# A change to a kernel

A Trainium2 kernel in raw Bass. Each change is traced through the code before it is run; then its result is given, and at the end why.

## The inputs

The reference program's inputs, by name, type and shape:

~~~text
x: float32 [4, 1024, 256]
ctx_1024: float32 [4, 77, 256]
_lenS2: int32 [4]
L0_attn_ln_w: float32 [256]
L0_attn_ln_b: float32 [256]
L0_attn_Wq: float32 [256, 256]
L0_attn_Wk: float32 [256, 256]
L0_attn_Wv: float32 [256, 512]
L0_attn_conv_q: float32 [256, 4]
L0_attn_conv_k: float32 [256, 4]
L0_attn_conv_v: float32 [512, 4]
L0_attn_Wb: float32 [256, 4]
L0_attn_Wa: float32 [256, 4]
L0_attn_A_log: float32 [4]
L0_attn_dt_bias: float32 [4]
L0_attn_Wg: float32 [256, 512]
L0_attn_norm_w: float32 [128]
L0_attn_Wo: float32 [512, 256]
L0_xattn_Wq: float32 [256, 1024]
L0_xattn_Wk: float32 [256, 1024]
L0_xattn_Wv: float32 [256, 1024]
L0_xattn_Wo: float32 [1024, 256]
L0_xattn_q_norm_w: float32 [64]
L0_xattn_k_norm_w: float32 [64]
L0_ffn_router_w: float32 [8, 256]
L0_ffn_gate_w: float32 [8, 256, 512]
L0_ffn_gate_b: float32 [8, 512]
L0_ffn_up_w: float32 [8, 256, 512]
L0_ffn_up_b: float32 [8, 512]
L0_ffn_down_w: float32 [8, 512, 256]
L0_ffn_down_b: float32 [8, 256]
~~~

## The kernel

This version passes the check below. Parts that the changes do not touch are left out, as marked.

~~~python
from contextlib import ExitStack, contextmanager
import numpy as np
import concourse.bass as bass
from concourse import mybir
P = 128
F32 = mybir.dt.float32
I32 = mybir.dt.int32
ALU = mybir.AluOpType
ACT = mybir.ActivationFunctionType
AX_X = mybir.AxisListType.X
BATCH, SEQ, D = 4, 1024, 256
KD = D // P
TILES = BATCH * SEQ // P
BLK = 4
BT = BLK * P
BLOCKS = TILES // BLK
H, HK, HV, TAPS = 4, 64, 128, 4
DK, DV = H * HK, H * HV
QKV = 2 * DK + DV
CHUNKS = SEQ // P
EPS = 1e-5
NORM_EPS = 1e-6
G_BETA, G_CUM, G_END, G_NEG, G_ALL = 0, H, 2 * H, 3 * H, 4 * H
GATES = 4 * H + 2
# ... lines 25 to 31 stand in the diff
FT = (TILES * P * 2) // P + NE - 1
REGION = TILES + 1
C_ID, C_LE, C_GT, C_GE, C_ONE = 0, P, 2 * P, 3 * P, 4 * P
HP = P // 2
C_LEV = 5 * P
# ... lines 37 to 46 left out
def constants():
# ... lines 48 to 56 left out
        at = C_LEV + n * HP // 2
        c[:, at:at + HP // 2] = (r // (2 * s) == k[:, :HP // 2] // s) & (r % (2 * s) >= s)
    one, other = np.arange(256) // 16, np.arange(256) % 16
# ... lines 60 to 80 left out
def project_stage(nc, a, s):
    with ExitStack() as ctx:
        sb = lambda n, shape: ctx.enter_context(nc.sbuf_tensor(n, shape, F32))
        bank = lambda n: ctx.enter_context(nc.psum_tensor(n, [P, 512], F32))
# ... lines 85 to 148 left out
        ss_done = sem("ss_done")
# ... lines 150 to 173 left out
        def _(sp):
            sp.dma_start(xin[0][:], x_v[0]).then_inc(x_in[0], 16)
            sp.dma_start(con[:], a["consts"]).then_inc(weights_in, 16)
            for k, w in enumerate((a["L0_attn_Wq"], a["L0_attn_Wk"], a["L0_attn_Wv"])):
                lo = (0, DK, 2 * DK)[k]
# ... lines 179 to 184 left out
            for k, w in enumerate((a["L0_attn_conv_q"], a["L0_attn_conv_k"], a["L0_attn_conv_v"])):
                lo, n = (0, DK // P, 2 * DK // P)[k], w.shape[0] // P
# ... lines 187 to 191 left out
            for k, w in enumerate((a["L0_attn_A_log"], a["L0_attn_dt_bias"])):
                sp.dma_start(head_row[:, k, :],
                             w.rearrange("(a h) -> a h", a=1).broadcast_to([P, H])).then_inc(weights_in, 16)
# ... lines 195 to 218 left out
        def _(pool):
# ... lines 220 to 222 left out
            with pool.Fori(0, BLOCKS // 2) as i:
                for b in range(2):
                    n = i * 2 + b
                    for k in range(2):
                        pool.wait_ge(tok_taken[0], n * (NCT // 2) + k + 1)
                        pool.wait_ge(tok_taken[1], n * (NCT // 2) + k + 1)
                        pool.wait_ge(ss_done, n)
# ... lines 230 to 307 left out
        def _(act):
# ... lines 309 to 315 left out
            def x_out(n, b):
                act.wait_ge(xT_done, n + 1)
                for c in range(KD):
                    nc.scalar.activation(xnT[b][:, c, :], ps_x[c][:], ACT.Identity,
                                         bias=ln_wb[:, 1, c:c + 1],
                                         scale=ln_wb[:, 0, c:c + 1]).then_inc(xnT_done, 1)
# ... lines 322 to 324 left out
            with act.Fori(0, BLOCKS // 2) as i:
                for b in range(2):
# ... lines 327 to 334 left out
                    def take_tokens(m):
# ... lines 336 to 338 left out
                        nc.scalar.activation(tok[b][:, :, m * P:(m + 1) * P],
                                             ps_t[m % 2][:].rearrange("p (t c) -> p t c", t=BLK),
                                             ACT.Copy).then_inc(tok_taken[m % 2], 1)
                    for j in range(NCT + 4):
                        if j < NCT:
# ... lines 344 to 346 left out
                            nc.scalar.activation(conv_y[j % 4][:], ps_j[j % 2][:], ACT.Copy,
                                                 scale=taps[:, j, TAPS - 1:TAPS]).then_inc(proj_taken[j % 2], 1)
# ... lines 349 to 359 left out
                        if j == NCT + 1:
                            block_sd(n + 2)
                            act.wait_ge(ss_done, n + 1)
# ... lines 363 to 366 left out
            nc.scalar.activation(sm[:, 2], sm[:, 1], ACT.Exp, scale=-1.0).then_inc(exps_done, 1)
# ... lines 368 to 372 left out
            sums = ps_ba[:, 0:3 * P].rearrange("p (k t h) -> p k t h", k=3, h=H)
            nc.scalar.activation(sm[:, 5], sums[:, 0], ACT.Exp).then_inc(cum_exp, 1)
            nc.scalar.activation(gb[:, :, G_CUM:G_CUM + H], sums[:, 0], ACT.Exp).then_inc(sums_exp, 1)
            nc.scalar.activation(sm[:, 1], sums[:, 1], ACT.Exp).then_inc(sums_exp, 1)
            for r in range(2):
                half = slice(r * HK, (r + 1) * HK)
# ... lines 379 to 382 left out
            nc.scalar.activation(aT[:], ps_g[:, 0:P], ACT.Copy).then_inc(step_sb, 1)
            act.wait_ge(step_sb, 1)
            nc.scalar.activation(aT[:, 0:1], aT[:, 0:1], ACT.Copy, scale=0.0).then_inc(aT_done, 1)
            act.wait_ge(cum_turned, 1)
            nc.scalar.activation(cT[:], ps_g[:, P:2 * P], ACT.Copy).then_inc(cT_done, 1)
        @block.vector
        def _(dve):
# ... lines 390 to 402 left out
            def normalise(n, b):
                dve.wait_ge(sd_done, n + 1)
                nc.vector.reciprocal(rstd[:], rstd[:]).then_inc(rstd_done, 1)
# ... lines 406 to 410 left out
            def logits_out(n):
# ... lines 412 to 414 left out
                nc.vector.tensor_copy(kept, logit if isinstance(n, int) else logit.unsqueeze(1)).then_inc(ba_sb, 1)
            def gates_out():
# ... lines 417 to 429 left out
                nc.vector.reciprocal(gb[:, :, G_BETA:G_BETA + H], sm[:, 0]).then_inc(beta_done, 1)
# ... lines 431 to 452 left out
            with dve.Fori(0, BLOCKS // 2) as i:
                for b in range(2):
# ... lines 455 to 470 left out
                    nc.vector.tensor_reduce(ss[:], sq[:].rearrange("p t (h d) -> p t h d", d=HK), AX_X,
                                            ALU.add).then_inc(ss_done, 1)
                    dve.wait_ge(norm_sd, n + 1)
                    nc.vector.reciprocal(rn[:], rn[:]).then_inc(norm_r, 1)
# ... lines 475 to 480 left out
def delta_stage(nc, a, s):
    with ExitStack() as ctx:
        sb = lambda n, shape: ctx.enter_context(nc.sbuf_tensor(n, shape, F32))
        sem = ctx.enter_context(stage_semaphores(nc))
        G, R, HALF = range(BATCH), range(2), range(2)
        per = lambda n, shape: [sb(f"{n}{b}", shape) for b in G]
# ... lines 487 to 498 left out
        NB, LANE = P // B0, B0 * B0
# ... lines 500 to 520 left out
        S = per("S", [P, 2, HV])
# ... lines 522 to 551 left out
        half = lambda k: slice(HP * k, HP * k + HP)
        at = lambda c, b: c * BATCH + b + 1
        LEVS, SLOTS = (4, 5), 16
# ... lines 555 to 564 left out
        def run(new, ready, tail, after=None, rest=None):
# ... lines 566 to 581 left out
        def _(sp):
# ... lines 583 to 602 left out
            def diagonals_out(c, par):
                sp.wait_ge(pk_done, at(c, BATCH - 1))
# ... lines 605 to 611 left out
            def inverses_out(c):
# ... lines 613 to 618 left out
                for k, t, out in ((1, XT16, t_out), (0, X16, u_out)):
                    for n in range(NB):
                        part, lo = slice(n * B0, (n + 1) * B0), n % (NB // 2) * B0
                        sp.dma_start(image[k, part, :, lo:lo + B0].rearrange("r u c -> u r c"),
                                     t[part, 0:LANE].rearrange("u (r c) -> u r c", r=B0)).then_inc(out, 16)
            def inverses_in(c):
                if c:
                    sp.wait_ge(z6_done, at(c - 1, BATCH - 1))
                sp.wait_ge(t_out, (c + 1) * NB * 16)
                sp.dma_start(T_all[:], image[1]).then_inc(t_in, 16)
                if c:
                    sp.wait_ge(y6_done, at(c - 1, BATCH - 1))
# ... lines 631 to 665 left out
        def _(pool):
            nc.gpsimd.memset(eps[:], EPS).then_inc(set_up, 1)
            for t in (U_all, T_all):
                nc.gpsimd.memset(t[:], 0.0).then_inc(set_up, 1)
            for b in G:
                nc.gpsimd.memset(S[b][:], 0.0).then_inc(set_up, 1)
                for k in R:
                    nc.gpsimd.memset(UF[k][b][:], 0.0).then_inc(set_up, 1)
            def diagonal(c, b):
                pool.wait_ge(qk_in[b], c * 80 + 80)
                if c:
                    pool.wait_ge(pq_done, at(c, b) - BATCH)
                nc.gpsimd.tensor_tensor(
# ... lines 679 to 681 left out
                    ident.unsqueeze(1).unsqueeze(1).broadcast_to([P, 2, 2, P]), ALU.mult).then_inc(diag_done, 1)
            def decayed(c, b, par):
# ... lines 684 to 686 left out
                nc.gpsimd.tensor_tensor(qkgT[par][b][:].rearrange("p (w t) j -> p w t j", w=2),
                                        qkT[b][:].rearrange("p (w t) j -> p w t j", w=2),
                                        grow[b][:].unsqueeze(1).broadcast_to([P, 2, 2, P]), ALU.mult).then_inc(qkg_done, 1)
# ... lines 690 to 719 left out
        def _(pe):
            pe.wait_ge(weights_in, 32)
            pe.wait_ge(set_up, 3 + 3 * BATCH)
            def products(c, w, free, crossed, done):
                def round_of(pair, k):
                    for t in range(2):
                        for b, r in ((pair[0], k), (pair[1], 1 - k)):
                            rows = half(r)
# ... lines 728 to 752 left out
            def ready(f, c, par):
# ... lines 754 to 789 left out
                if f in X_AT:
                    lev, some = X_AT[f]
                    for b in some:
                        pe.wait_ge(y_sb, lat(c, lev, b))
                        for k in range(H):
                            for r in HALF:
                                lo = 4 * HP + k * HP if lev < LEVS[-1] else k * P + r * HP
# ... lines 797 to 877 left out
        def _(act):
            act.wait_ge(weights_in, 32)
            act.wait_ge(set_up, 3 + 3 * BATCH)
            def new(f, c, par):
                if f in (1, 2):
                    for b in (FIRST, SECOND)[f - 1]:
# ... lines 884 to 886 left out
                        nc.scalar.activation(flat(qkT[b]), M[b][:], ACT.Copy).then_inc(qkT_sb, 1)
            def ready(f, c, par):
                if f in X_AT:
                    lev, some = X_AT[f]
                    for b in some:
                        act.wait_ge(x_done, lat(c, lev, b))
                        if lev < LEVS[-1]:
                            nc.scalar.activation(flat(U[b]), M[b][:, 4 * HP:8 * HP], ACT.Copy).then_inc(x_sb, 1)
# ... lines 895 to 900 left out
                if f in Y6_AT:
                    for b in Y6_AT[f]:
                        act.wait_ge(y6_done, at(c, b))
                        nc.scalar.activation(UF[par][b][0:HP, :, HP:P],
                                             M[b][0:HP, 0:4 * HP].rearrange("p (k j) -> p k j", k=H), ACT.Copy,
                                             scale=-1.0).then_inc(u12_sb, 1)
            def updates_out(c, b):
                act.wait_ge(u_done, at(c, b))
                nc.scalar.activation(flat(u[b]), A[b % 2], ACT.Copy).then_inc(u_sb, 1)
# ... lines 910 to 920 left out
            def gated_out(c, b):
                act.wait_ge(ogT_done, at(c, b))
                nc.scalar.activation(flat(ogT[b]), A[b % 2], ACT.Copy, scale=norm_w[:, 0:1]).then_inc(ogT_sb, 1)
# ... lines 924 to 926 left out
            def normed(c, b):
                act.wait_ge(sh_done, at(c, b))
                nc.scalar.activation(x1t[b][:], x1t[b][:], ACT.Identity, bias=shift[b][:, 0:1],
                                     scale=rstd[b][:, 0:1]).then_inc(x1_done, 1)
# ... lines 931 to 943 left out
        def _(dve):
# ... lines 945 to 970 left out
            def each(v, m, left, right):
                shape = [P, m, m, m]
                for q in range(B0 // (2 * m)):
                    last = nc.vector.tensor_tensor(
# ... lines 975 to 1050 left out
            def gated(c, b):
                dve.wait_ge(rs_sd, at(c, b))
                nc.vector.reciprocal(ssum[b][:], ssum[b][:]).then_inc(rs_done, 1)
# ... lines 1054 to 1072 left out
            def norm_terms(c, b):
                dve.wait_ge(sd_done, at(c, b))
                nc.vector.reciprocal(rstd[b][:], rstd[b][:]).then_inc(r_done, 1)
# ... lines 1076 to 1083 left out
                if f == 7:
                    residual(c, b)
                if f == 9:
                    norm_terms(c, b)
            def after(f, c, par, b):
# ... lines 1089 to 1094 stand in the diff
        bank = lambda n: ctx.enter_context(nc.psum_tensor(n, [P, 512], F32))
        sem = ctx.enter_context(stage_semaphores(nc))
        XJ = XW // P
        G = range(BATCH)
        per = lambda n, shape: [sb(f"{n}{b}", shape) for b in G]
        con = s["con"]
        w_k = sb("xw_k", [P, KD, XW])
        w_v = sb("xw_v", [P, KD, XW])
        w_o = sb("xw_o", [P, XJ, D])
        nw = sb("xnw", [P, 2])
        eps = sb("eps3", [P, 1])
        cx = sb("cx", [P, BATCH, D])
        cxT = sb("cxT", [P, KD, BATCH, CTX])
        k_sb = per("k_sb", [P, XW])
        k_sq = sb("k_sq", [P, XW])
# ... lines 1110 to 1116 stand in the diff
        madd = sb("madd3", [P, BATCH, CTX])
        blank = sb("blank3", [P, NE * REGION, ENT])
        ps_c = [bank(f"ps_c{h}") for h in range(2)]
        ps_k = [bank(f"ps_k{h}") for h in range(2)]
        ps_v = [bank(f"ps_v{h}") for h in range(2)]
        ps_kT = [bank(f"ps_kT{h}") for h in range(2)]
        (ctx_in, weights_in, wv_in, set_up, nw_done, cxT_done, cxT_sb, k_done, vT_done, k_out, sq_done, ss_done,
         sd_done, r_done, rm_done, len_done, valid_done, m_half, madd_done, k_scaled, kT_done, kT_sb, vT_sb,
         vw_done, vw_low, vw_high, stored, blank_set) = [
            sem(f"c_{n}") for n in
            ("ctx_in weights_in wv_in set_up nw_done cxT_done cxT_sb k_done vT_done k_out sq_done ss_done sd_done "
# ... lines 1128 to 1130 left out
        PAIRS = XJ // 2
# ... lines 1132 to 1134 left out
        def _(sp):
            sp.dma_start(cx[0:CTX], a["ctx_1024"].rearrange("b p d -> p b d")).then_inc(ctx_in, 16)
            sp.dma_start(w_k[:], a["L0_xattn_Wk"].rearrange("(k p) n -> p k n", p=P)).then_inc(weights_in, 16)
            sp.dma_start(ctx_len[:], a["_lenS2"].rearrange("(a b) -> a b", a=1).broadcast_to([P, BATCH])
                         ).then_inc(weights_in, 16)
            for k, w in enumerate((a["L0_xattn_q_norm_w"], a["L0_xattn_k_norm_w"])):
                for r in range(2):
                    sp.dma_start(nw[r * XD:(r + 1) * XD, k:k + 1], w.rearrange("(p a) -> p a", a=1)
# ... lines 1143 to 1149 left out
            for b in G:
                sp.wait_ge(kT_sb, 2 * b + 2)
                sp.dma_start(s["kT"][b], kT[b][:]).then_inc(stored, 16)
                sp.wait_ge(vw_low, PAIRS * (b + 1))
                sp.wait_ge(vw_high, PAIRS * (b + 1))
                sp.dma_start(s["vw"][b].rearrange("(h k) d -> k h d", k=CTX), vw[b][0:CTX]).then_inc(stored, 16)
            sp.wait_ge(stored, 16 * (2 + 2 * BATCH))
# ... lines 1157 to 1164 stand in the diff
                                    float(2 * TILES * P), None, ALU.add).then_inc(blank_set, 1)
            nc.gpsimd.tensor_scalar(blank[:, :, 2], con[:, C_COL:C_COL + 1].broadcast_to([P, NE * REGION]), 0.0, None,
                                    ALU.add).then_inc(blank_set, 1)
        @block.tensor
        def _(pe):
            pe.wait_ge(ctx_in, 16)
            for b in G:
                for c in range(KD):
                    lo = ((b % 2) * KD + c) * P
                    mm = pe.transpose(ps_c[b // 2][:, lo:lo + CTX], cx[0:CTX, b, c * P:(c + 1) * P],
# ... lines 1175 to 1194 left out
            def values_out(b, m):
# ... lines 1196 to 1199 left out
                for k in range(2):
                    j = 2 * m + k
                    for r in range(2):
                        mm = pe.matmul(vw_banks(b, m)[r][0:CTX, k * D:(k + 1) * D],
                                       vT[r * XD:(r + 1) * XD, j, b, :], w_o[r * XD:(r + 1) * XD, j, :],
                                       start=True, stop=True)
                mm.then_inc(vw_done, 1)
            for b in G:
# ... lines 1208 to 1217 left out
                values(2 * b + 1)
            pe.wait_ge(vT_sb, XJ)
            for b in G:
                keys_turned(b)
                for m in range(PAIRS):
# ... lines 1223 to 1229 stand in the diff
                nc.scalar.activation(cxT[:, :, 2 * h:2 * h + 2].rearrange("p c b j -> p b c j"),
                                     ps_c[h][:].rearrange("p (b c j) -> p b c j", b=2, c=KD)[:, :, :, 0:CTX],
                                     ACT.Copy).then_inc(cxT_sb, 1)
            for b in G:
                act.wait_ge(k_done, b + 1)
                for h in range(2):
                    nc.scalar.activation(k_sb[b][0:CTX, h * 512:(h + 1) * 512], ps_k[h][0:CTX, :], ACT.Copy
                                         ).then_inc(k_out, 1)
                act.wait_ge(k_out, 2 * b + 2)
                if b:
                    act.wait_ge(ss_done, b)
                nc.scalar.activation(k_sq[0:CTX, :], k_sb[b][0:CTX, :], ACT.Square).then_inc(sq_done, 1)
            for b in G:
                act.wait_ge(ss_done, b + 1)
                nc.scalar.activation(ss[b][0:CTX, :], ss[b][0:CTX, :], ACT.Sqrt, bias=eps[0:CTX, 0:1], scale=1.0 / XD
                                     ).then_inc(sd_done, 1)
# ... lines 1246 to 1260 stand in the diff
        def _(dve):
            dve.wait_ge(weights_in, 16 * 6)
            nc.vector.tensor_tensor(nw[:, 0:1], nw[:, 0:1], nw[:, 1:2], ALU.mult).then_inc(nw_done, 1)
            nc.vector.tensor_scalar(len_f[:], ctx_len[:], 1.0, None, ALU.mult).then_inc(len_done, 1)
            dve.wait_ge(len_done, 1)
            nc.vector.tensor_tensor(valid[:], con[:, C_COL:C_COL + 1].broadcast_to([P, BATCH]), len_f[:], ALU.is_lt
                                    ).then_inc(valid_done, 1)
            for b in G:
                nc.vector.tensor_scalar(madd[:, b], con[:, C_IOTA:C_IOTA + CTX], len_f[:, b:b + 1], None, ALU.is_lt
                                        ).then_inc(m_half, 1)
            dve.wait_ge(m_half, BATCH)
            nc.vector.tensor_scalar(madd[:], madd[:], -1.0, 1e30, ALU.add, ALU.mult).then_inc(madd_done, 1)
            dve.wait_ge(valid_done, 1)
            def scaled(b):
                dve.wait_ge(sd_done, b + 1)
                nc.vector.reciprocal(ss[b][0:CTX, :], ss[b][0:CTX, :]).then_inc(r_done, 1)
# ... lines 1277 to 1280 left out
                v = k_sb[b][0:CTX, :].rearrange("p (h d) -> p h d", d=XD)
                nc.vector.tensor_tensor(v, v, ss[b][0:CTX, :].unsqueeze(2).broadcast_to([CTX, XH, XD]), ALU.mult
                                        ).then_inc(k_scaled, 1)
            for b in G:
                for j in (2 * b, 2 * b + 1):
                    dve.wait_ge(vT_done, j + 1)
                    nc.vector.tensor_copy(vT[:, j].rearrange("p b k -> p (b k)"), ps_v[j % 2][:, 0:BATCH * CTX]
                                          ).then_inc(vT_sb, 1)
                dve.wait_ge(sq_done, b + 1)
                nc.vector.tensor_reduce(ss[b][0:CTX, :], k_sq[0:CTX, :].rearrange("p (h d) -> p h d", d=XD), AX_X,
                                        ALU.add).then_inc(ss_done, 1)
            for b in G:
# ... lines 1293 to 1299 stand in the diff
    with ExitStack() as ctx:
        sb = lambda n, shape: ctx.enter_context(nc.sbuf_tensor(n, shape, F32))
        bank = lambda n: ctx.enter_context(nc.psum_tensor(n, [P, 512], F32))
        sem = ctx.enter_context(stage_semaphores(nc))
        T, R = range(BLK), range(2)
# ... lines 1305 to 1311 stand in the diff
        x2_v = s["x2"].rearrange("(n t) p d -> n p t d", t=BLK)
        con = s["con"]
        late, last = s["late"][:], s["last"][:]
        QN, XN, WN, VN = XJ * BT, KD * BT, KD * XW, KCH * D
        w_q = last[:, QN:QN + WN].rearrange("p (c n) -> p c n", c=KD)
        w_r = sb("w_r", [P, KD, NE])
# ... lines 1318 to 1324 stand in the diff
        qT = [r[:, 0:QN].rearrange("p (j t) -> p j t", j=XJ) for r in (late, last)]
        q2 = late[:, QN:2 * QN].rearrange("p (j t) -> p j t", j=XJ)
        ss = sb("ss4", [P, BT])
        rq = sb("rq", [P, BLK, XH])
        sc = two("sc", [P, KEYS])
        mx = two("mx", [P, XH])
        den = two("den", [P, XH])
        aT = two("aT", [P, KCH, P])
# ... lines 1333 to 1351 left out
        of = sb("of4", [P, FT, NE])
# ... lines 1353 to 1355 left out
        mv = sb("mv4", [P, BLK, 2])
        rstd = sb("rstd4", [P, BLK])
        shift = sb("shift4", [P, BLK])
        S = [bank(f"xS{k}") for k in range(3)]
# ... lines 1360 to 1377 stand in the diff
        def rows(c):
            return min(P, KEYS - c * P)
        @block.sync
        def _(sp):
            sp.dma_start(xq, x1_v[0]).then_inc(xq_in, 16)
            sp.dma_start(w_q, a["L0_xattn_Wq"].rearrange("(k p) n -> p k n", p=P)).then_inc(wq_in, 16)
            def load_kv(b):
                k = b % 2
                sp.dma_start(kT[k][:], s["kT"][b]).then_inc(kv_in, 16)
                sp.dma_start(madd[k][:], s["madd"][b]).then_inc(kv_in, 16)
                sp.dma_start(vw[k][:, 0:KCH - 1, :], s["vw"][b, 0:(KCH - 1) * P].rearrange("(c p) d -> p c d", p=P)
                             ).then_inc(kv_in, 16)
                sp.dma_start(vw[k][0:rows(KCH - 1), KCH - 1, :], s["vw"][b, (KCH - 1) * P:KEYS]).then_inc(kv_in, 16)
# ... lines 1391 to 1399 left out
            for n in range(BLOCKS):
# ... lines 1401 to 1406 left out
                if n % 2 == 0 and n // 2 + 1 < BATCH:
# ... lines 1408 to 1410 left out
                if n:
                    store_x2(n - 1)
                if 1 <= n <= 4:
                    load_experts_early(sp, a, s, (2 * n - 2, 2 * n - 1))
# ... lines 1415 to 1421 stand in the diff
        @block.gpsimd
        def _(pool):
            nc.gpsimd.memset(eps[:, 0:1], EPS).then_inc(set_up, 1)
            nc.gpsimd.memset(eps[:, 1:2], XD * EPS).then_inc(set_up, 1)
            nc.gpsimd.memset(ent[:], 0.0).then_inc(set_up, 1)
            nc.gpsimd.memset(ids[:], 0.0).then_inc(set_up, 1)
            pool.wait_ge(set_up, 4)
            nc.gpsimd.memset(ent[:, :, 0, 3], 1.0).then_inc(set_up, 1)
            for t in T:
                for k in R:
                    nc.gpsimd.tensor_scalar(ids[:, t, k, 1:2], con[:, C_COL:C_COL + 1],
                                            float((k * TILES + t) * P), None, ALU.add).then_inc(set_up, 1)
                nc.gpsimd.tensor_scalar(ids[:, t, :, 2], con[:, C_COL:C_COL + 1].broadcast_to([P, 2]), float(t * P), None,
                                        ALU.add).then_inc(set_up, 1)
            for e in range(NE):
                nc.gpsimd.memset(cum[:, BLK, e:e + 1], float(e * REGION * P)).then_inc(set_up, 1)
            nc.gpsimd.tensor_scalar(k128[:], con[:, C_IOTA:C_IOTA + TILES], float(P), None, ALU.mult).then_inc(set_up, 1)
# ... lines 1439 to 1445 left out
            def add_mask(g):
# ... lines 1447 to 1449 left out
                pool.wait_ge(sc_taken, 3 * g + 3)
                nc.gpsimd.tensor_tensor(v, v, madd[b % 2][:].unsqueeze(1).broadcast_to([P, XH, CTX]), ALU.add
                                        ).then_inc(masked, 1)
            def normed(g):
                v = heads(sc[g % 2][:])
# ... lines 1455 to 1457 left out
            for n in range(BLOCKS):
                for t in T:
                    g = n * BLK + t
                    normed(g)
                    if g + 1 < TILE_N:
# ... lines 1463 to 1467 left out
            pool.wait_ge(list_out, 16 * BLOCKS * BLK * 2)
        @block.tensor
        def _(pe):
            def x1_turned(m):
# ... lines 1472 to 1478 stand in the diff
                mm.then_inc(x1T_done, 1)
            def queries(m, j):
                if j == 0:
                    pe.wait_ge(x1T_sb, m * KD + KD)
                if m or j:
                    pe.wait_ge(q_sb, m * XJ + j)
# ... lines 1485 to 1487 left out
            def square_sums(m):
                pe.wait_ge(q2_done, m * XJ + XJ)
                if m >= 2:
                    pe.wait_ge(x2T_sb, (m - 1) * 2)
                for j in range(XJ):
# ... lines 1493 to 1495 left out
                mm.then_inc(ss_done, 1)
            def sums_turned(m):
                pe.wait_ge(ss_sb, m + 1)
                for t in T:
                    mm = pe.transpose(X[:, t * P:(t + 1) * P], ss[:, t * P:(t + 1) * P], ident)
                mm.then_inc(ssT_done, 1)
            def scores(g, rider=None):
                n, t = g // BLK, g % BLK
                b = n // 2
# ... lines 1505 to 1520 stand in the diff
                    pe.wait_ge(scaled, g + 1)
                if u >= 2:
                    pe.wait_ge(tr_taken, u - 1)
                for c in range(*TR_C[k]):
                    i = c - TR_C[k][0]
                    mm = pe.transpose(TB[u % 2][0:rows(c), i * P:(i + 1) * P], sc[g % 2][:, c * P:c * P + rows(c)], ident)
                mm.then_inc(tr_done, 1)
            def attended(g):
# ... lines 1529 to 1532 left out
                for c in range(KCH):
                    mm = pe.matmul(O[:, (g % 2) * D:(g % 2 + 1) * D], aT[g % 2][0:rows(c), c, :],
                                   vw[b % 2][0:rows(c), c, :], start=c == 0, stop=c == KCH - 1)
# ... lines 1536 to 1574 left out
            for n in range(BLOCKS):
                for t in T:
# ... lines 1577 to 1593 left out
                    if g + 2 < TILE_N:
                        rider = None
                        if t == 2 and n:
                            rider = lambda to, m=n - 1: logits(m, to)
                        if t == 0 and n >= 2:
                            rider = lambda to, m=n - 2: counts(m, to)
# ... lines 1600 to 1621 left out
        def _(act):
            def x1_out(m):
                act.wait_ge(x1T_done, m + 1)
                for c in range(KD):
                    nc.scalar.activation(x1T[:, c, :], (Q, X)[c][:], ACT.Copy).then_inc(x1T_sb, 1)
            def query_out(m, j):
                act.wait_ge(q_done, m * XJ + j + 1)
                nc.scalar.activation(qT[m % 2][:, j, :], Q[:], ACT.Copy).then_inc(q_sb, 1)
                if m:
                    act.wait_ge(ss_done, m)
                act.wait_ge(q_sb, m * XJ + j + 1)
                nc.scalar.activation(q2[:, j, :], qT[m % 2][:, j, :], ACT.Square).then_inc(q2_done, 1)
            def sums_out(m):
                act.wait_ge(ss_done, m + 1)
                if m:
                    act.wait_ge(ssT_done, m)
                nc.scalar.activation(ss[:], X[:], ACT.Sqrt, bias=eps[:, 1:2]).then_inc(ss_sb, 1)
            def exponentials(g):
                act.wait_ge(sub_done, g + 1)
                nc.scalar.activation(sc[g % 2][:], sc[g % 2][:], ACT.Exp).then_inc(exp_done, 1)
            def weights_out(g, k):
# ... lines 1643 to 1646 left out
                lo, hi = TR_C[k]
                if k < 2:
                    nc.scalar.activation(aT[g % 2][:, lo:hi, :], TB[u % 2][:].rearrange("p (c j) -> p c j", j=P),
                                         ACT.Copy).then_inc(tr_taken, 1)
# ... lines 1651 to 1658 left out
            def x2_norm(n):
                act.wait_ge(sh_done, n + 1)
                for t in T:
                    z = nc.scalar.activation(x2t[:, t, :], x2t[:, t, :], ACT.Identity, bias=shift[:, t:t + 1],
                                             scale=rstd[:, t:t + 1])
                z.then_inc(x2_done, 1)
            def x2_out_of_psum(n, k):
                act.wait_ge(x2T_done, n * 2 + k + 1)
                nc.scalar.activation(x2T[:, 2 * k:2 * k + 2], X[:].rearrange("p (t c j) -> p t c j", c=KD, j=P),
                                     ACT.Copy).then_inc(x2T_sb, 1)
# ... lines 1669 to 1671 left out
            act.wait_ge(set_up, 2)
# ... lines 1673 to 1721 left out
        def _(dve):
# ... lines 1723 to 1735 left out
            def top_two(m):
# ... lines 1737 to 1740 left out
                one = pr[:].unsqueeze(3).broadcast_to([P, BLK, NE, NE])
# ... lines 1742 to 1757 left out
            def entries(m):
                dve.wait_ge(counted, m + 1)
                if m == 0:
                    dve.wait_ge(set_up, SET_UP)
# ... lines 1762 to 1779 left out
            def tile_list():
                link(V.tensor_tensor(ct[:], cum[:, BLK], con[:, C_REG:C_REG + NE], ALU.subtract))
                link(V.tensor_tensor(many[:], ct[:].unsqueeze(2).broadcast_to([P, NE, TILES]),
                                     k128[:].unsqueeze(1).broadcast_to([P, NE, TILES]), ALU.is_gt))
                link(V.tensor_reduce(nt[:], many[:], AX_X, ALU.add))
                link(V.tensor_tensor_scan(ct[:], con[:, C_ONE:C_ONE + NE], nt[:], 0.0, ALU.mult, ALU.add))
                link(V.tensor_tensor(of[:], con[:, C_IOTA:C_IOTA + FT].unsqueeze(2).broadcast_to([P, FT, NE]),
                                     ct[:].unsqueeze(1).broadcast_to([P, FT, NE]), ALU.is_ge))
                link(V.tensor_reduce(off[:], of[:], AX_X, ALU.add))
                link(V.tensor_tensor(of[:], of[:], nt[:].unsqueeze(1).broadcast_to([P, FT, NE]), ALU.mult))
# ... lines 1790 to 1794 left out
                V.tensor_copy(s["tile_r"][:], skip[:]).then_inc(listed, 1)
                V.tensor_copy(s["tile_e"][:], off[:]).then_inc(listed, 1)
            def rq_out(m):
                dve.wait_ge(ssT_done, m + 1)
# ... lines 1799 to 1822 stand in the diff
                dve.wait_ge(masked, g + 1)
                nc.vector.tensor_reduce(mx[g % 2][:], v, AX_X, ALU.max).then_inc(mx_done, 1)
                dve.wait_ge(mx_done, g + 1)
                nc.vector.tensor_tensor(v, v, over_keys(mx[g % 2][:]), ALU.subtract).then_inc(sub_done, 1)
            def sums(g):
                dve.wait_ge(exp_done, g + 1)
                if g >= 2:
                    dve.wait_ge(scaled, g - 1)
                nc.vector.tensor_reduce(den[g % 2][:], heads(sc[g % 2][:]), AX_X, ALU.add).then_inc(sum_done, 1)
                dve.wait_ge(sum_done, g + 1)
                nc.vector.reciprocal(den[g % 2][:], den[g % 2][:]).then_inc(den_done, 1)
# ... lines 1834 to 1853 left out
            def norm_terms(n):
                dve.wait_ge(sd_done, n + 1)
                nc.vector.reciprocal(rstd[:], rstd[:]).then_inc(r_done, 1)
# ... lines 1857 to 1864 left out
            for n in range(BLOCKS):
                for t in T:
# ... lines 1867 to 1880 left out
                    if g + 2 < TILE_N:
                        rider = None
                        if t == 2 and n:
                            rider = lambda frm, m=n - 1: logits_out(m, frm)
                        if t == 0 and n >= 2:
                            rider = lambda frm, m=n - 2: counts_out(m, frm)
# ... lines 1887 to 1917 left out
def load_experts_late(eng, a, s):
# ... lines 1919 to 1921 left out
    eng.dma_start(s["b_d"], a["L0_ffn_down_b"].unsqueeze(0).broadcast_to([P, NE, D])).then_inc(s["late_in"], 16)
# ... lines 1923 to 1926 left out
def expert_stage(nc, a, s):
    with ExitStack() as ctx:
        sb = lambda n, shape, dt=F32: ctx.enter_context(nc.sbuf_tensor(n, shape, dt))
        bank = lambda n: ctx.enter_context(nc.psum_tensor(n, [P, 512], F32))
        sem = ctx.enter_context(stage_semaphores(nc))
        R, Q, W = range(4), range(2), range(8)
# ... lines 1933 to 1935 left out
        rows = [sb(f"rows6_{q}", [P, ENT]) for q in W]
# ... lines 1937 to 1960 left out
        def _(sp):
            for j in range(FT):
# ... lines 1963 to 1966 left out
                sp.dma_start(rows[q][:], lists[bass.ds(r, 1)].rearrange("n p c -> (n p) c")).then_inc(rows_in[q], 16)
# ... lines 1968 to 2081 left out
        def _(dve):
            def indices(j):
# ... lines 2084 to 2087 left out
                nc.vector.tensor_copy(idx[q][:], rows[q][:, 1:3]).then_inc(idx_done, 1)
# ... lines 2089 to 2127 left out
def final_stage(nc, a, s, out):
    with ExitStack() as ctx:
# ... lines 2130 to 2141 left out
        set_up, st_done, mv_done, sd_done, r_done, sh_done, z_sum, z_done, z_out = [
            sem(f"f_{n}") for n in "set_up st_done mv_done sd_done r_done sh_done z_sum z_done z_out".split()]
# ... lines 2144 to 2155 left out
        def _(pool):
            nc.gpsimd.memset(eps[:], EPS).then_inc(set_up, 1)
        @block.scalar
        def _(act):
            act.wait_ge(set_up, 1)
            def finish(n):
                act.wait_ge(sh_done, n + 1)
                for t in T:
                    last = nc.scalar.activation(z[n][:, t, :], z[n][:, t, :], ACT.Identity, bias=shift[n][:, t:t + 1],
                                                scale=rstd[n][:, t:t + 1])
# ... lines 2166 to 2175 left out
        def _(dve):
            def norm_terms(n):
                dve.wait_ge(sd_done, n + 1)
                nc.vector.reciprocal(rstd[n][:], rstd[n][:]).then_inc(r_done, 1)
# ... lines 2180 to 2195 left out
def build(nc, a, out):
    dram = lambda n, shape: nc.dram_tensor(n, shape, F32, kind="Internal").ap()
    s = {
        "qkvg": dram("qkvg", [TILES, P, QKV + DV]),
        "gb": dram("gb", [TILES, P, GATES]),
        "step": dram("step", [TILES * H, P]),
        "cum": dram("cum", [TILES * H, P]),
# ... lines 2203 to 2209 stand in the diff
        "y": dram("y", [2 * TILES + 1, P, D]),
        "list": dram("list", [NE * REGION * P, ENT]),
    }
    with ExitStack() as kept, stage_semaphores(nc) as sem:
        sb = lambda n, shape, dt=F32: kept.enter_context(nc.sbuf_tensor(n, shape, dt))
# ... lines 2215 to 2220 left out
        with ExitStack() as experts:
# ... lines 2222 to 2226 left out
            s["last"] = ex("last", [P, XW // P * BT + KD * XW + (XH * CTX + P - 1) // P * D])
# ... lines 2228 to 2251 left out
~~~

## The check

Each version is built for the chip and then run in the instruction-level simulator with its race detector on. The run must end, and the outputs must be finite and agree with the reference within bounds. A version can fail by a data race, a semaphore race, a deadlock, NaN or inf, wrong values, a read of memory that it has not written, or a refusal by the build. The simulator fills memory that was never written with NaN and refuses most reads of bytes that still belong to an earlier tile.

## Change 1, to the kernel above

~~~diff
--- before.py
+++ after.py
@@ -25,7 +25,7 @@
 DECAY_FLOOR = -200.0
 XH, XD, CTX = 16, 64, 77
 XW = XH * XD
-KC = CTX + CTX % 2
+X_RUN = 6
 NE, FF = 8, 512
 FK = FF // P
 ENT = 4
@@ -1089,6 +1089,9 @@
                 if f == 3:
                     gated(c, b)
             run(new, ready, tail, after, rest)
+def slots(j, r, n=1):
+    lo = r * X_RUN + j if j < X_RUN else 2 * X_RUN + r * (XW // P - X_RUN) + j - X_RUN
+    return slice(lo, lo + n)
 def context_stage(nc, a, s):
     with ExitStack() as ctx:
         sb = lambda n, shape: ctx.enter_context(nc.sbuf_tensor(n, shape, F32))
@@ -1110,7 +1113,7 @@
         vT = sb("vT3", [P, XJ, BATCH, CTX])
         vw = per("vw3_", [P, XH, D])
         ss = per("ss3_", [P, XH])
-        kT = per("kT3_", [P, XJ, 2, KC])
+        kT = per("kT3_", [P, XJ, CTX])
         ctx_len = ctx.enter_context(nc.sbuf_tensor("ctx_len", [P, BATCH], I32))
         len_f = sb("len_f", [P, BATCH])
         valid = sb("valid", [P, BATCH])
@@ -1157,8 +1160,6 @@
         @block.gpsimd
         def _(pool):
             nc.gpsimd.memset(eps[:], EPS).then_inc(set_up, 1)
-            for b in G:
-                nc.gpsimd.memset(kT[b][:], 0.0).then_inc(set_up, 1)
             nc.gpsimd.memset(blank[:], 0.0).then_inc(blank_set, 1)
             pool.wait_ge(blank_set, 1)
             nc.gpsimd.tensor_scalar(blank[:, :, 1], con[:, C_COL:C_COL + 1].broadcast_to([P, NE * REGION]),
@@ -1223,7 +1224,7 @@
                     values_out(b, m)
         @block.scalar
         def _(act):
-            act.wait_ge(set_up, 1 + BATCH)
+            act.wait_ge(set_up, 1)
             act.wait_ge(nw_done, 1)
             for h in range(2):
                 act.wait_ge(cxT_done, h + 1)
@@ -1246,15 +1247,13 @@
             for b in G:
                 act.wait_ge(kT_done, b + 1)
                 for h in range(2):
-                    for r in range(2):
-                        rows = slice(r * XD, (r + 1) * XD)
-                        y = nc.scalar.activation(kT[b][rows, 4 * h:4 * h + 4, r, 0:CTX],
-                                                 ps_kT[h][rows, :].rearrange("p (c j) -> p c j", c=4)[:, :, 0:CTX],
-                                                 ACT.Copy, scale=nw[rows, 0:1])
+                    y = nc.scalar.activation(kT[b][:, 4 * h:4 * h + 4, :],
+                                             ps_kT[h][:].rearrange("p (c j) -> p c j", c=4)[:, :, 0:CTX],
+                                             ACT.Copy, scale=nw[:, 0:1])
                     y.then_inc(kT_sb, 1)
                 for m in range(PAIRS):
                     act.wait_ge(vw_done, b * PAIRS + m + 1)
-                    nc.scalar.activation(vw[b][0:CTX, 4 * m:4 * m + 3:2, :],
+                    nc.scalar.activation(vw[b][0:CTX, slots(2 * m, 0, 2), :],
                                          vw_banks(b, m)[0][0:CTX, :].rearrange("p (k d) -> p k d", d=D), ACT.Copy
                                          ).then_inc(vw_low, 1)
         @block.vector
@@ -1293,7 +1292,7 @@
                 scaled(b)
                 for m in range(PAIRS):
                     dve.wait_ge(vw_done, b * PAIRS + m + 1)
-                    nc.vector.tensor_copy(vw[b][0:CTX, 4 * m + 1:4 * m + 4:2, :],
+                    nc.vector.tensor_copy(vw[b][0:CTX, slots(2 * m, 1, 2), :],
                                           vw_banks(b, m)[1][0:CTX, :].rearrange("p (k d) -> p k d", d=D)
                                           ).then_inc(vw_high, 1)
 def cross_stage(nc, a, s):
@@ -1305,7 +1304,7 @@
         XJ = XW // P
         KEYS = XH * CTX
         KCH = (KEYS + P - 1) // P
-        SB_J = ((0, 3), (3, 6), (6, 8))
+        SB_H = ((0, X_RUN), (X_RUN, 2 * X_RUN), (2 * X_RUN, XH))
         TR_C = ((0, 4), (4, 8), (8, KCH))
         two = lambda n, shape: [sb(f"{n}{k}", shape) for k in R]
         x1_v = s["x1"].rearrange("(n t) p d -> n p t d", t=BLK)
@@ -1318,7 +1317,7 @@
         eps = sb("eps4", [P, 2])
         xq = late[:, 2 * QN + XN:2 * QN + XN + BLK * D].rearrange("p (t d) -> p t d", t=BLK)
         xr = sb("xr4", [P, BLK, D])
-        kT = two("kT4_", [P, XJ, 2, KC])
+        kT = two("kT4_", [P, XJ, CTX])
         vw = [last[:, QN + WN:QN + WN + VN].rearrange("p (c d) -> p c d", d=D), sb("vw4_1", [P, KCH, D])]
         madd = two("madd4_", [P, CTX])
         x1T = late[:, 2 * QN:2 * QN + XN].rearrange("p (c t) -> p c t", c=KD)
@@ -1360,18 +1359,18 @@
         TB = [bank(f"xT{k}") for k in R]
         Q, X, O = bank("xQ"), bank("xX"), bank("xO")
         names = ("steps shifted exped picked counted placed list_out seen listed wq_in wr_in set_up xq_in xr_in kv_in x2_out x1T_done x1T_sb q_done q_sb q2_done "
-                 "ss_done ss_sb ssT_done rq_half rq_done sc_done sc_taken masked mx_done sub_done exp_done sum_done "
+                 "ss_done ss_sb ssT_done rq_part sc_even sc_odd sc_rest sc_crossed sc_taken masked mx_done sub_done exp_done sum_done "
                  "den_done scaled tr_done tr_taken at_done y_done st_done mv_done sd_done r_done sh_done x2_done "
                  "x2T_done x2T_sb lg_done lg_sb cn_done").split()
         (steps, shifted, exped, picked, counted, placed, list_out, seen, listed, wq_in, wr_in, set_up, xq_in, xr_in, kv_in, x2_out, x1T_done, x1T_sb, q_done, q_sb, q2_done,
-         ss_done, ss_sb, ssT_done, rq_half, rq_done, sc_done, sc_taken, masked, mx_done, sub_done, exp_done, sum_done,
+         ss_done, ss_sb, ssT_done, rq_part, sc_even, sc_odd, sc_rest, sc_crossed, sc_taken, masked, mx_done, sub_done, exp_done, sum_done,
          den_done, scaled, tr_done, tr_taken, at_done, y_done, st_done, mv_done, sd_done, r_done, sh_done, x2_done,
          x2T_done, x2T_sb, lg_done, lg_sb, cn_done) = [sem(f"x_{n}") for n in names]
         block = ctx.enter_context(nc.Block())
         ident = con[:, C_ID:C_ID + P]
         heads = lambda t: t.rearrange("p (h c) -> p h c", c=CTX)
         over_keys = lambda t: t.unsqueeze(2).broadcast_to([P, XH, CTX])
-        RIDE = 4 * KC + 8
+        RIDE = 4 * CTX + 12
         SET_UP = 5 + 3 * BLK + NE + 1
         JOBS = {0: (3, 4, 5), 1: (6, 7), 2: (0,), 3: (1, 2)}
         TILE_N = BLOCKS * BLK
@@ -1415,7 +1414,7 @@
                 if n == BLOCKS - 1:
                     sp.wait_ge(ss_done, BLOCKS)
                     load_experts_late(sp, a, s)
-                    sp.wait_ge(sc_done, 3 * TILE_N)
+                    sp.wait_ge(sc_rest, TILE_N)
                     load_experts_last(sp, a, s)
             store_x2(BLOCKS - 1)
             sp.wait_ge(x2_out, 16 * BLOCKS)
@@ -1472,7 +1471,7 @@
                 pe.wait_ge(xq_in, m * 16 + 16)
                 if m:
                     pe.wait_ge(q_sb, m * XJ)
-                    pe.wait_ge(rq_done, m)
+                    pe.wait_ge(rq_part, 3 * m)
                 for c in range(KD):
                     for t in T:
                         mm = pe.transpose((Q, X)[c][:, t * P:(t + 1) * P], xq[:, t, c * P:(c + 1) * P], ident)
@@ -1505,16 +1504,27 @@
                 if t == 0:
                     pe.wait_ge(q_sb, n * XJ + XJ)
                     pe.wait_ge(kv_in, b * 64 + 64)
-                for k, (lo, hi) in enumerate(SB_J):
-                    if g:
-                        pe.wait_ge(sc_taken, 3 * (g - 1) + k + 1)
-                    for j in range(lo, hi):
-                        mm = pe.matmul(S[k][:, (j - lo) * 2 * KC:(j - lo + 1) * 2 * KC],
-                                       qT[n % 2][:, j, t * P:(t + 1) * P],
-                                       kT[b % 2][:, j].rearrange("p r c -> p (r c)"), start=True, stop=True)
-                    if k == 2 and rider:
-                        mm = rider(S[2][:, RIDE:RIDE + 2 * BLK * NE])
-                    mm.then_inc(sc_done, 1)
+                def one(j, r):
+                    half = slice(r * XD, (r + 1) * XD)
+                    bank, lo = (0, 1)[r] if j < X_RUN else 2, slots(j, r).start
+                    at = (lo - SB_H[bank][0]) * CTX
+                    return pe.matmul(S[bank][:, at:at + CTX], qT[n % 2][half, j, t * P:(t + 1) * P],
+                                     kT[b % 2][half, j, :], start=True, stop=True)
+                if g:
+                    pe.wait_ge(sc_taken, 3 * g)
+                for i in range(XJ):
+                    if i == X_RUN:
+                        pe.wait_ge(sc_crossed, g + 1)
+                    even = one(i, 0)
+                    odd = one((i + X_RUN) % XJ, 1)
+                    if i == XJ - X_RUN - 1:
+                        odd.then_inc(sc_crossed, 1)
+                    if i == X_RUN - 1:
+                        even.then_inc(sc_even, 1)
+                odd.then_inc(sc_odd, 1)
+                if rider:
+                    even = rider(S[2][:, RIDE:RIDE + 2 * BLK * NE])
+                even.then_inc(sc_rest, 1)
             def weights_turned(g, k):
                 u = 3 * g + k
                 if k == 0:
@@ -1799,24 +1809,23 @@
                 if m:
                     dve.wait_ge(sc_taken, 3 * BLK * m)
                 sums = X[:].rearrange("p (t g i) -> p t g i", t=BLK, i=32)
-                for k in range(2):
-                    nc.vector.reciprocal(rq[:, :, 8 * k:8 * k + 8].rearrange("p t (g r) -> p t g r", r=2),
-                                         sums[:, :, :, 2 * k:2 * k + 2]).then_inc((rq_half, rq_done)[k], 1)
+                for j, n, lo, span in ((0, 4, 0, X_RUN), (4, X_RUN - 4, 0, X_RUN), (X_RUN, XJ - X_RUN, 2 * X_RUN, XJ - X_RUN)):
+                    to = rq[:, :, lo:lo + 2 * span].rearrange("p t (r g) -> p t g r", r=2)
+                    nc.vector.reciprocal(to[:, :, j % X_RUN:j % X_RUN + n, :],
+                                         sums[:, :, j % 4:j % 4 + n, 2 * (j // 4):2 * (j // 4) + 2]).then_inc(rq_part, 1)
             def scaled_out(g, rider=None):
                 n, t = g // BLK, g % BLK
                 if t == 0:
-                    dve.wait_ge(rq_half, n + 1)
-                    dve.wait_ge(rq_done, n + 1)
+                    dve.wait_ge(rq_part, 3 * n + 3)
                 if g >= 2:
                     dve.wait_ge(tr_done, 3 * g - 3)
-                for k, (lo, hi) in enumerate(SB_J):
-                    w = 2 * (hi - lo)
-                    dve.wait_ge(sc_done, 3 * g + k + 1)
+                for k, (lo, hi) in enumerate(SB_H):
+                    dve.wait_ge((sc_even, sc_odd, sc_rest)[k], g + 1)
                     if k == 2 and rider:
                         rider(S[2][:, RIDE:RIDE + 2 * BLK * NE])
-                    nc.vector.tensor_tensor(heads(sc[g % 2][:])[:, 2 * lo:2 * hi, :],
-                                            S[k][:, 0:w * KC].rearrange("p (h c) -> p h c", c=KC)[:, :, 0:CTX],
-                                            rq[:, t, 2 * lo:2 * hi].unsqueeze(2).broadcast_to([P, w, CTX]), ALU.mult
+                    nc.vector.tensor_tensor(heads(sc[g % 2][:])[:, lo:hi, :],
+                                            S[k][:, 0:(hi - lo) * CTX].rearrange("p (h c) -> p h c", c=CTX),
+                                            rq[:, t, lo:hi].unsqueeze(2).broadcast_to([P, hi - lo, CTX]), ALU.mult
                                             ).then_inc(sc_taken, 1)
             def maximum(g):
                 v = heads(sc[g % 2][:])
@@ -2203,7 +2212,7 @@
         "lanes": dram("lanes", [P, 256]),
         "image": dram("image", [2, P, BATCH * H, HP]),
         "x1": dram("x1", [TILES, P, D]),
-        "kT": dram("kT", [BATCH, P, XW // P, 2, KC]),
+        "kT": dram("kT", [BATCH, P, XW // P, CTX]),
         "vw": dram("vw", [BATCH, XH * CTX, D]),
         "madd": dram("madd", [BATCH, P, CTX]),
         "x2": dram("x2", [TILES, P, D]),
~~~

### Trace

1. Hunks in order.
 - `KC` goes and `X_RUN = 6` comes.
 - `slots(j, r, n)` is new: a head order.
 - Context `kT` becomes `[P, XJ, CTX]`, and its four memsets and their `set_up` increments go.
 - The ScalarE wait becomes `set_up` 1.
 - One ScalarE copy per `h` replaces two.
 - `vw` is written at `slots(...)`, on ScalarE for r = 0 and VectorE for r = 1.
 - `SB_J` becomes `SB_H`, and cross `kT` shrinks.
 - Semaphores `rq_half, rq_done, sc_done` become `rq_part, sc_even, sc_odd, sc_rest, sc_crossed`.
 - `RIDE` becomes `4 * CTX + 12`.
 - The SP wait before `load_experts_last` becomes `sc_rest`.
 - `x1_turned` waits on `rq_part`.
 - `scores` is rewritten as K=64 matmuls into S[0..2].
 - The reciprocals become three, and `scaled_out` reads by slot.
 - DRAM `kT` shrinks.

2. Head order: do `slots`, `SB_H`, `vw` and `rq` agree? XW // P is 8. r = 0, j = 0..5 gives slots 0..5; r = 1 gives 6..11; (6,0), (7,0), (6,1), (7,1) give 12, 13, 14, 15. `vw` for m = 0, 1, 2, 3 takes 0:2, 2:4, 4:6, 12:14 for r = 0 and 6:8, 8:10, 10:12, 14:16 for r = 1. Together that is all 16 slots, each once. Index k within the bank holds j = 2m+k, so the pair lands in order.

3. `rq`: the old code put j = 4k+g, r at `sums[:, :, g, 2k + r]`. New trip (0, 4, 0, 6) writes slots r*6 + 0..3 from g 0:4, columns 0:2. Trip (4, 2, 0, 6) writes r*6 + 4..5 from g 0:2, columns 2:4. Trip (6, 2, 12, 2) has j % 6 = 0 and writes 12 + r*2 + 0..1 from g 2:4, columns 2:4. All match the slots. The operands have partition plus three free dims, which fits the 4-D layout, and one input is in PSUM. Three increments per block meet `3 * m` and `3 * n + 3`.

4. Context `kT`: is every byte written before `sp.dma_start(s["kT"][b], kT[b][:])`? Each h writes 128 partitions, j 4h..4h+3, all 77 columns, so h = 0, 1 cover the tile, and `kT_sb` reaches 2b+2 before the store. The full-partition read of `ps_kT[h]` joins two halves that were both read before, and `scale=nw[:, 0:1]` joins the two scales. The removed memsets served the zero padding, which no read names now. The printed waiter on their count is reduced to 1 for the eps memset.

5. PSUM layout: bank 0 takes 6 * 77 = 462 columns, bank 1 the same, bank 2 takes 308, within 512. RIDE = 308 + 12 = 320, and with 64 columns it ends at 384. Each score matmul has `start=True, stop=True`, so clearing of bits in the bank harms no open sum: nothing accumulates across the matmuls.

6. Do row tiles collide? Partitions 0-63 and 64-127 are different row tiles, and the Trainium skill's PSUM page says that different row tiles may not access one bank at the same time. Trip i = 0: even j = 0 to S[0], odd j = 6 to S[2]. i = 1: S[0], and odd j = 7 to S[2] with `sc_crossed`. i = 2..5: even to S[0], odd j = 0..3 to S[1]. i = 6: PE waits `sc_crossed` at g+1, then even j = 6 goes to S[2], odd j = 4 to S[1]. i = 7: even j = 7 to S[2], odd j = 5 to S[1]. The two streams meet in S[2] only across that wait, which the i = 1 odd matmul satisfies. This closes.

7. From one tile to the next: `pe.wait_ge(sc_taken, 3 * g)` at the head means all three VectorE reads of the tile before are done. VectorE reaches those after `sc_even`, `sc_odd`, `sc_rest` at g, all issued by the earlier call, so no cycle forms; the old third trip waited on the same 3g. S[0] is read after even j = 5, S[1] after odd j = 5, S[2] after even j = 7 or the rider.

8. The three completion increments are not equivalent, so who uses each as a proxy for the whole tile? Issue order at i = 7 is `even = one(7, 0)`, then `odd = one(5, 1)`. After the loop `odd` gets `sc_odd`, and `even.then_inc(sc_rest, 1)` falls on the even matmul when no rider exists. With a rider, `even` is rebound to a later matmul and the order flips. So without a rider `sc_rest` fires on an instruction that precedes the last odd matmul.

9. Which tile is the last? Riders need t == 2 or t == 0 in the loop over g with `g + 2 < TILE_N`. TILE_N is 32; if the call is for tile g + 2, which the printed bound suggests, tile 31 comes from g = 29, t = 1: no rider. So the 32nd `sc_rest` comes from `one(7, 0)` of tile 31.

10. SP then runs `sp.wait_ge(sc_rest, TILE_N)` followed by `load_experts_last(sp, a, s)`. Tile 31 has n = 7, and `qT[n % 2]` is `qT[1]`, which is `last[:, 0:QN]` (QN = 8 * 512 = 4096). The odd matmul still outstanding reads `qT[1][64:128, 5, 384:512]`, floats 2944..3071 of `last`. Does anything order that read before the DMA? `sc_rest` is attached to the earlier matmul. The TensorE page has matmuls complete in program order, so completion of the even one says nothing about the odd one issued after it. `sc_odd` is waited on only by VectorE in the printed lines, and SP waits on nothing else between. The old `sc_done` at 3 * TILE_N was attached to the last matmul of the last bank, so it covered every read.

11. Does `load_experts_last` write those floats? Its body is left out. The name, `s["last"]` being shared through `experts`, and the wait on the final score matmul placed just before it all point to a load into `last` that waited for `qT[1]` reads. `last` holds 4096 + 2048 + 2560 = 8704 floats, and a load that avoided the first 4096 would not have needed the final scores. Overlap is likely though not printed.

12. Remaining places: the K = 64 operands start at partitions 0 and 64 on both sides, legal row tiles; `kT` space shrinks. `x1_turned` overwrites Q and X only after `rq_part` 3m, all three reads. Queries that rewrite `qT` are fed by matmuls issued after the scores they would disturb, so `q_done` covers the odd stream.

13. Forecast: layout, head order and bank traffic hold. The weak point is `sc_rest` standing for the whole of tile 31 before the DMA into `last`, while an odd matmul that reads `qT[1]` may still run. An unordered TensorE read against an SP DMA write is what a race detector reports, whichever one wins in time. The doubt left is the unseen range of `load_experts_last`.

Verdict before the run: it fails with a data race (chance of passing: 23 in 100).

### Result

The version failed with a data race.

~~~text
RaceCondition: Single-core race (core 0)
WRITE(last) without proper synchronization with prior op READ(last) which is PE instruction #5307, but this WRITE is only synchronized with PE instructions through #5306. The current op is SDMA packets on HWDGE queue of SP (qSPDynamicHW) engines 0,1,2,3,4,5,6,7,8,9,10,11,12,13,14,15 (#607 on engine 0).
Prior Instruction I-11700 :  PE Matmult out=[dt.float32@xS1_set+385:[[512, 128], [1, 77]]] in=[dt.float32@kT4_1_set+39809:[[616, 64], [1, 77]], dt.float32@last_set+560000:[[8704, 64], [1, 128]]] start_tensor_calc=True stop_tensor_calc=True tile_size=(64, 128) tile_position=(64, 0)  update:S[x_sc_odd]++1
Current Instruction I-9415 :  SP DMACopy out=[dt.float32@last_set+512:[[8704, 128], [1024, 8], [1, 512]]] in=[dt.float32@in_L0_ffn_up_b_set:[[0, 128], [512, 8], [1, 512]]] queue=qSPDynamicHW mode=Copy oob_is_err=True cce_op=AluOpType.bypass single_packet=False ant_dge_precooked=True  update:S[last_in]+=16
~~~

## Trying a fix

Steps 8 and 10 found it: PE #5307, the `sc_odd` matmul, reads `last`; the SP write is ordered only through #5306, the even matmul carrying `sc_rest`. Offset 385 in `xS1` is 5 * 77, so it is `one(5, 1)`. SP needs the 32nd `sc_odd` too.

~~~diff
--- before.py
+++ after.py
@@ -1416,4 +1416,5 @@
                     load_experts_late(sp, a, s)
                     sp.wait_ge(sc_rest, TILE_N)
+                    sp.wait_ge(sc_odd, TILE_N)
                     load_experts_last(sp, a, s)
             store_x2(BLOCKS - 1)
~~~

Each `scores` call adds one to `sc_odd`, so the count reaches 32 only at tile 31's last odd matmul. With `sc_rest` beside it, both streams are finished before the DMA. PE needs nothing that SP does after this wait, as with the old wait on the final scores, so no deadlock should form. The doubt left is a second fault behind the first, such as a row-tile order or a left-out wait that relied on the old bank sequence. Chance of passing: 88 in 100.

The patched version passed the check.

The pass confirms that ordering the DMA after the last odd matmul removes the reported race; the patched version was not run on a chip. It cures the fault and keeps the split streams. It gives up only the overlap of that DMA with the last odd matmul. The forecast's "PE needs nothing that SP does after this wait" rests partly on left-out lines, though the run ended without a deadlock. The printed lines show no other place to mend.

## Why change 1 failed

The rule is the race detector's: a write must be ordered after every earlier read of the same bytes. The TensorE page of the Trainium skill has matmuls complete in order, so a finished even matmul proves nothing about an odd one issued later. Before the change, `sc_done`'s third increment sat on the last score matmul, or on the rider after it, and covered every read.

On a chip nothing orders the pair either, though the DMA page's roughly 0.6 µs HWDGE first-byte latency likely lets the read finish first (not run).

The trace in hindsight. The forecast before the first run was right. Steps 8 and 10 decided it, and they hold.

Step 9's last tile without a rider rested on the left-out loop, and step 11's overlap on the left-out loader. The message settles both. The synchronised instruction directly precedes the odd one. The DMA writes 512 floats at 512, 1536, 2560 and so on, so it covers floats 2560..3071 and with them step 10's 2944..3071.

Step 12's claim on the rewriting of `qT` leans on the left-out loop too. The patched version's pass shows no further fault in the simulator.

To carry over. When one completion count is split into several for interleaved instruction streams, check for each old waiter which instruction now carries its increment, and whether another stream's later read of the same buffer is still uncovered, including the last trip where a rider is absent.
